# A change to a kernel

A Trainium2 kernel in raw Bass. Each change is traced through the code before it is run; then its result is given, and at the end why.

## The inputs

From the reference program:

~~~python
kernel_name = 'mk_perceiver_d2_seqx_r8_da69f1'
~~~

The reference program's inputs, by name, type and shape:

~~~text
x: float32 [2, 128, 128]
ctx_1024: float32 [2, 2048, 128]
mask_Bx1xSxS2_ff0: float32 [2, 1, 128, 2048]
L0_xattn_wq: float32 [128, 16, 8]
L0_xattn_wk: float32 [128, 16, 8]
L0_xattn_wv: float32 [128, 16, 8]
L0_xattn_wo: float32 [16, 8, 128]
L0_attn_W_dq: float32 [64, 128]
L0_attn_W_uq: float32 [128, 64]
L0_attn_W_dkv: float32 [64, 128]
L0_attn_W_uk: float32 [128, 64]
L0_attn_W_uv: float32 [128, 64]
L0_attn_W_o: float32 [128, 128]
L0_ffn_W: float32 [8, 128, 128]
L0_ffn_b: float32 [8, 128]
L0_ffn_logits: float32 [8]
L0_ffn_u: float32 [8]
L1_xattn_Wq: float32 [128, 128]
L1_xattn_Wk: float32 [128, 128]
L1_xattn_Wv: float32 [128, 128]
L1_xattn_Wo: float32 [128, 128]
L1_xattn_bo: float32 [128]
L1_attn_attn_w: float32 [384, 128]
L1_attn_attn_b: float32 [384]
L1_attn_out_w: float32 [128, 128]
L1_attn_out_b: float32 [128]
L1_ffn_router_weight: float32 [16, 128]
L1_ffn_e_bias: float32 [16]
L1_ffn_gate_w: float32 [16, 64, 128]
L1_ffn_up_w: float32 [16, 64, 128]
L1_ffn_down_w: float32 [16, 128, 64]
L1_ffn_sh_gate_w: float32 [128, 128]
L1_ffn_sh_up_w: float32 [128, 128]
L1_ffn_sh_down_w: float32 [128, 128]
~~~

## The kernel

This version passes the check below. Parts that the changes do not touch are left out, as marked.

~~~python
from contextlib import ExitStack
import numpy as np
import concourse.bass as bass
from concourse import mybir
F32 = mybir.dt.float32
BF16 = mybir.dt.bfloat16
U16 = mybir.dt.uint16
U32 = mybir.dt.uint32
I32 = mybir.dt.int32
ALU = mybir.AluOpType
ACT = mybir.ActivationFunctionType
AX = mybir.AxisListType
P = 128
B = 2
H = 16
HD = P // H
SK = 2048
NP = H // 2
NN = NP * B
KB = SK // P
PARTS = 3
# ... lines 22 to 28 left out
VP = 32
# ... lines 30 to 38 left out
U = 4
# ... lines 40 to 66 left out
SUF_BANK = 2
X_UNIT = (9, 11, 12, 13, 14)
# ... lines 69 to 74 stand in the diff
            return ctx.enter_context(nc.sbuf_tensor(name, shape, dt))
        sems = {}
        def S(name):
            if name not in sems:
                sems[name] = ctx.enter_context(nc.semaphore(name))
            return sems[name]
        bank = ctx.enter_context(nc.psum_tensor("bank", [P, 8, 512], F32))
        kscr = nc.dram_tensor("k_scratch", (2, B, PARTS, H, HD, SK), BF16, kind="Internal").ap()
# ... lines 83 to 89 left out
        selq = sb("selq", [P, 2 * PARTS * P], BF16)
        selk = sb("selk", [4 * HD, PARTS * P], BF16)
        rep = sb("rep", [PARTS * E, FB * P], BF16)
        ident_b = sb("ident_b", [P, P], BF16)
# ... lines 94 to 98 left out
        q_rows = sb("q_rows", [P, NP, B * P], BF16)
        q_rest = sb("q_rest", [P, B * P])
        q_parts = sb("q_parts", [P, PARTS, B * P], BF16)
        q_exp = [sb(f"q_exp{i}", [P, P], BF16) for i in range(2)]
        mx = [sb(f"mx{i}", [P, 4, 2]) for i in range(2)]
        negm = [sb(f"negm{i}", [P, 2]) for i in range(2)]
# ... lines 105 to 111 stand in the diff
        st = sb("st", [P, B, 6])
        mv = sb("mv", [P, B, 2])
        ve = sb("ve", [P, B])
# ... lines 115 to 118 left out
        xn = sb("xn", [P, B, P])
        xnT = sb("xnT", [P, B * P])
# ... lines 121 to 123 left out
        v32 = halves[:, :, 4 * P:4 * P + H * VP].rearrange("p b (h w) -> p b h w", h=H)
# ... lines 125 to 128 left out
        q_s = sb("q_s", [P, B, P])
        k_s = sb("k_s", [P, B, P])
# ... lines 131 to 133 left out
        e_fill = sb("e_fill", [P, B, H])
        o_fill = sb("o_fill", [P, B, H, VW])
# ... lines 136 to 141 stand in the diff
        v_eff = sb("v_eff", [64, P])
        wk_eff = sb("wk_eff", [P, P])
        wv_eff = sb("wv_eff", [P, P])
# ... lines 145 to 169 left out
        combT = sb("combT", [PARTS * E, B * P], BF16)
# ... lines 171 to 175 left out
        def B_(k, w=P):
            return wB[:, PK_B[k]:PK_B[k] + w]
        def C_(k):
            return wC[:, PK_C[k]:PK_C[k] + P]
        def R_(k, w=P):
            return wR[0:1, PK_R[k]:PK_R[k] + w]
        ident = A_("ident")
        ones_row = R_("ones")
        sel_o = B_("sel_o", 128)
# ... lines 185 to 187 left out
        WO = [A_("wo0"), B_("wo1")]
        o_sums, l_sums = bank[:, 6, 2 * P:3 * P], bank[:, 6, 3 * P:4 * P]
        x_out = bank[:, 6, P:2 * P]
        def norms(ph):
            return NORMS.index(ph) + 1
        def turns(ph):
            return sum(p not in ("n1a", "n4a") for p in NORMS[:NORMS.index(ph) + 1])
        def rows_of(ph, b):
            return sum(len(HALVES.get(p, (0, 1))) for p in NORMS[:NORMS.index(ph)]) + HALVES.get(ph, (0, 1)).index(b) + 1
# ... lines 197 to 206 stand in the diff
        def r_bank(k):
            return (5, 6, 3, 2)[k]
# ... lines 209 to 212 left out
        def load_head(eng, l, p, b, u, a):
            for kp in range(PARTS):
                times = K_TIMES[kp]
                row = a * HOFF + K_BASE[kp]
                src = kscr[l, b, kp, p * 2 + a:p * 2 + a + 1, :, :].rearrange("h d t -> (h d) t")
                src = src.unsqueeze(1).to_broadcast([HD, times, SK])
                eng.dma_start(kpair[u][row:row + times * HD, :], src).then_inc(S(f"k_loaded{u}"), 16)
        block = ctx.enter_context(nc.Block())
        @block.sync
        def _(sp):
            sp.dma_start(wA[:, 0:PK_A1_W], packA[:, 0:PK_A1_W]).then_inc(S("in_A"), 16)
            sp.dma_start(ctxT_s[:, 0:1024], ctxT[:, 0:1024]).then_inc(S("in_ctx0"), 16)
            sp.dma_start(wA[:, PK_A1_W:PK_A_W], packA[:, PK_A1_W:PK_A_W]).then_inc(S("in_A2"), 16)
            sp.dma_start(ctxT_s[:, 1024:2048], ctxT[:, 1024:2048]).then_inc(S("in_ctx1"), 16)
            sp.dma_start(selq[:, :].bitcast(U16), selq_d).then_inc(S("in_selq"), 16)
            for b in range(B):
                sp.dma_start(mask_s[:, b, :], mask[b, 0, :, :]).then_inc(S(f"in_mask{b}"), 16)
# ... lines 230 to 232 left out
            def store_k(l, b, half):
                sp.wait_ge(S("k_low"), 8 * l + 4 * b + 2 * half + 2)
                t = half * SK // 2
                for kp in range(PARTS):
                    sp.dma_start(kscr[l, b, kp, :, :, t:t + SK // 2],
                                 kparts[:, kp, b * SK + t:b * SK + t + SK // 2]).then_inc(S(f"k_stored{b}"), 16)
            def load_k(l, p, b, u):
                for a in range(2):
                    load_head(sp, l, p, b, u, a)
            def cross_k(l, n):
# ... lines 243 to 249 stand in the diff
            sp.wait_ge(S("k_ones"), U - 1)
            cross_k(0, 1)
            sp.dma_start(wB[:, 0:PK_B1_W], packB[:, 0:PK_B1_W]).then_inc(S("in_C"), 16)
            sp.dma_start(wC[:, :], packC).then_inc(S("in_C"), 16)
            cross_k(0, 2)
            sp.dma_start(wB[:, PK_B1_W:PK_B_W], packB[:, PK_B1_W:PK_B_W]).then_inc(S("in_B"), 16)
# ... lines 256 to 264 left out
            sp.dma_start(wM[:, :], packM).then_inc(S("in_M"), 16)
            sp.dma_start(rep[:, :].bitcast(U16), rep_d).then_inc(S("in_M"), 16)
            sp.dma_start(cm[:, :, :, :].rearrange("p t c k -> p (t c k)").bitcast(U16), cm_d).then_inc(S("in_M"), 16)
# ... lines 268 to 280 left out
            sp.wait_ge(S("y_ready"), 2)
            sp.dma_start(out.rearrange("b t d -> t b d"), x).then_inc(S("out_done"), 16)
            sp.wait_ge(S("out_done"), 16)
        @block.gpsimd
        def _(pool):
# ... lines 286 to 293 left out
            def clear_v(b):
                pool.wait_ge(S("pv_done"), 4 * NP * (b + 1))
                pool.memset(v32[:, b, :, :], 0.0).then_inc(S("v32_zero"), 1)
# ... lines 297 to 308 stand in the diff
                    .then_inc(S("v_biased"), 1)
# ... lines 310 to 314 left out
            def split_q():
                q = slice(P, 2 * P)
                pool.wait_ge(S("q_full"), 2)
                pool.tensor_tensor(q_rest[:, q], q_rest[:, q], q_parts[:, 0, q], ALU.subtract).then_inc(S("q_pool"), 1)
                pool.wait_ge(S("q_pool"), 1)
                pool.tensor_copy(q_parts[:, 1, q], q_rest[:, q]).then_inc(S("q_pool"), 1)
# ... lines 321 to 339 left out
            def cross(l):
                g0 = NN * l
                for i in range(4 - K_LATE[l]):
                    split_k(l, i)
                for n in range(NN):
                    g = g0 + n
# ... lines 346 to 352 stand in the diff
                        .then_inc(S("m_rows"), 1)
                    if n < K_LATE[l]:
                        split_k(l, 4 - K_LATE[l] + n)
                    if l == 0 and n == 5:
                        pool.memset(s_neg[:, :, :], 0.0).then_inc(S("neg_zero"), 1)
                    if l == 0 and n == 9:
                        clear_v(0)
                    if n == 10:
                        norm(("n1a", "n4a")[l])
                    if n == 14:
                        expand_q(l, 0)
# ... lines 364 to 366 left out
            pool.tensor_copy(ident_b[:, :], ident).then_inc(S("idents"), 1)
# ... lines 368 to 390 left out
        def _(act):
# ... lines 392 to 394 left out
            def link(ins):
                chain[0] += 1
                ins.then_inc(S("act_link"), 1)
                act.wait_ge(S("act_link"), chain[0])
            def copy(dst, src, scale=1.0):
                return act.activation(dst, src, ACT.Copy, scale=scale)
# ... lines 401 to 416 left out
            def half_q(l, b, src):
                if l:
                    act.wait_ge(S("bq_s"), 1)
                    return act.activation(q_s[:, b, :], src, ACT.Identity, bias=bq_s[:, :], scale=SCALE)
                return copy(q_s[:, b, :], src, SCALE)
            def half_k(l, b, src):
                if l:
                    return act.activation(k_s[:, b, :], src, ACT.Identity, bias=B_("bk", 1))
                return copy(k_s[:, b, :], src)
            def half_v(l, b, src):
                act.wait_ge(S("v32_ones"), b + 1)
                return copy(v32[:, b, :, 0:HD], src.rearrange("p (h d) -> p h d", d=HD))
            def query(l):
                act.wait_ge(S("q_proj"), l + 1)
                copy(q_parts[:, 0, :], bank[:, 1, 0:256], SCALE).then_inc(S("q_high"), 1)
            def put_rows(l, k):
                act.wait_ge(S("q_placed"), l + 1)
                copy(q_rows[:, 2 * k:2 * k + 2, :], bank[:, Q_BANK[k], :].rearrange("p (i q) -> p i q", i=2)) \
                    .then_inc(S("q_rows"), 1)
# ... lines 436 to 479 stand in the diff
                        stage_k(0, i)
                        prep_v(0, 4 + i)
                else:
                    act.wait_ge(S("q_proj"), 3)
                    copy(q_parts[:, 0, P:2 * P], x_out, SCALE).then_inc(S("q_full"), 1)
                    copy(q_rest[:, P:2 * P], x_out, SCALE).then_inc(S("q_full"), 1)
# ... lines 486 to 510 stand in the diff
            def self_attention(l):
                def exp_fill(b):
                    act.wait_ge(S("s_neg"), 2 * l + b + 1)
                    act.activation(e_fill[:, b, :].rearrange("p (g j) -> p g j", g=4),
                                   s_max_of(b), ACT.Exp,
                                   bias=B_("fill", 1)).then_inc(S("e_fill"), 1)
                def exp_group(b, g):
                    act.wait_ge(S("st_done"), 8 * l + 4 * b + g + 1)
                    act.activation(s_sb[:, 4 * b + g, :], bank[:, S_BANK[b][g], :], ACT.Exp).then_inc(S("s_exp"), 1)
                def flat(b):
                    act.wait_ge(S("pv_self"), 8 * l + 4 * b + 4)
                    copy(o_flat[:, b, :], bank[:, PV_BANK[b], :]).then_inc(S("o_flat2"), 1)
# ... lines 523 to 526 left out
                half_k(l, 1, bank[:, 4, 0:P]).then_inc(S("k_s"), 1)
                half_q(l, 1, bank[:, 5, 0:P]).then_inc(S("q_s"), 1)
# ... lines 529 to 618 left out
        def _(dve):
            chain = [0]
            def link(ins):
                chain[0] += 1
                ins.then_inc(S("dve_link"), 1)
                dve.wait_ge(S("dve_link"), chain[0])
# ... lines 625 to 639 left out
            def rows(ph):
# ... lines 641 to 647 left out
                for b in bs:
                    V.tensor_scalar(xn[:, b, :], x[:, b, :], mv[:, b, 0:1], rstd[:, b:b + 1],
                                    ALU.subtract, ALU.mult).then_inc(S("norm_xn"), 1)
# ... lines 651 to 660 left out
                rows(ph)
# ... lines 662 to 679 stand in the diff
                dve.wait_ge(S("k_high"), k + 1)
# ... lines 681 to 704 left out
            def cross(l):
                g0 = NN * l
                def maxima(n, w):
                    dve.wait_ge(S("a_done"), 4 * (g0 + n) + w + 1)
                    V.tensor_reduce(mx[n % 2][:, w, :], bank[:, 2 * (w % 2):2 * (w % 2) + 2, :], AX.X, ALU.max) \
                        .then_inc(S("max_done"), 1)
                def negate(n):
                    dve.wait_ge(S("max_done"), 4 * (g0 + n + 1))
                    if g0 + n >= 2:
                        dve.wait_ge(S("m_rows"), g0 + n - 1)
                    V.tensor_reduce(negm[n % 2][:, :], mx[n % 2][:, :, :].rearrange("p w a -> p a w"), AX.X, ALU.max,
                                    negate=True).then_inc(S("neg_done"), 1)
                if l:
                    dve.wait_ge(S("q_placed"), 2)
                    V.tensor_copy(q_rows[:, 4:8, 0:P].rearrange("p (g i) q -> p g i q", g=2),
                                  bank[:, 4:6, 0:2 * P].rearrange("p g (i q) -> p g i q", i=2)).then_inc(S("q_rows2"), 1)
# ... lines 721 to 737 stand in the diff
                        add_bias(biases[:, 0, :], lambda: dve.wait_ge(S("in_bias"), 16))
                        V.tensor_scalar(bq_s[:, :], B_("bq", 1), SCALE, None, ALU.mult).then_inc(S("bq_s"), 1)
# ... lines 740 to 748 stand in the diff
                        rows(("n1a", "n4a")[l])
# ... lines 750 to 757 stand in the diff
            def self_attention(l, within=None):
                def s_max(b, i):
                    if i == 0:
                        dve.wait_ge(S("sa_done"), 2 * l + b + 1)
                    if l == 0 and b == 0 and i == 0:
                        dve.wait_ge(S("neg_zero"), 1)
                    last = V.tensor_reduce(s_max_of(b)[:, 2 * i:2 * i + 2, :],
                                           bank[:, S_BANK[b][2 * i]:S_BANK[b][2 * i] + 2, :].rearrange("p g (j k) -> p g j k", j=4),
                                           AX.X, ALU.max, negate=True)
# ... lines 767 to 930 left out
        def _(pe):
            T = nc.tensor
            def mm(out_, lhsT, rhs, start=True, stop=True, **kw):
                return T.matmul(out_, lhsT=lhsT, rhs=rhs, start=start, stop=stop, **kw)
# ... lines 935 to 973 left out
            def group(g):
                return slice(32 * g, 32 * g + 32)
# ... lines 976 to 985 left out
            def half_query(b, o, c=0):
                pe.wait_ge(S("norm_xnT"), turns(("n3a", "n3b")[b]))
                mm(bank[:, o, c:c + P], WQ[1], xnT[:, b * P:(b + 1) * P]).then_inc(S("q_proj"), 1)
            def half_turn(ph, out_):
                b = HALVES[ph][0]
                pe.wait_ge(S("norm_xn"), rows_of(ph, b))
                T.transpose(out_, xn[:, b, :], ident).then_inc(S("norm_xnTp"), 1)
            def half_ff(ph, b, o):
                pe.wait_ge(S("norm_xnT"), turns(ph))
                mm(bank[:, o, 0:P], xnT[:, b * P:(b + 1) * P], wsel[:, :]).then_inc(S("ff_out"), 1)
            def half_place():
                for i in range(2):
                    for s in range(PARTS):
                        for g in range(4):
                            r = slice(32 * g, 32 * g + 32)
                            c = (i * PARTS + s) * P
                            last = mm(bank[:, Q_BANK[g], i * P:(i + 1) * P], selq[r, c:c + P], q_parts[r, s, 0:P],
# ... lines 1003 to 1017 stand in the diff
                        for g in range(4):
                            r = slice(32 * g, 32 * g + 32)
                            o = (i * PARTS + s) * P
                            last = mm(bank[:, Q_BANK[g], i * 256:(i + 1) * 256], selq[r, o:o + P],
                                      q_parts[r, s, :], start=(s == 0), stop=(s == PARTS - 1))
# ... lines 1023 to 1083 stand in the diff
                    elif w == 0:
                        pe.wait_ge(S(f"k_loaded{n % U}"), K_LOADS * 16 * ((g0 + n) // U + (n % U > 0)))
                    if 4 * (g0 + n) + w >= 2:
                        pe.wait_ge(S("max_done"), 4 * (g0 + n) + w - 1)
                def a_head(n, w, a):
# ... lines 1089 to 1092 left out
                    if masked:
                        last = mm(o, ident, mask_s[:, n // NP, keys], start=False)
                    return last
                def b_unit(n, j):
# ... lines 1097 to 1120 stand in the diff
                            last = mm(bank[row:row + VW, 7, n % 4 * P:(n % 4 + 1) * P], v_all[l][:, n // NP, 4 * k + t, n % NP * 2 + a, :],
                                      probs[:, 2 * (k % 2) + a, t * P:(t + 1) * P],
# ... lines 1123 to 1138 stand in the diff
                    if l and i == 1:
                        pe.wait_ge(S("k_staged"), 7)
# ... lines 1141 to 1148 left out
                    if l == 0 and i == 0:
                        pe.wait_ge(S("v_copied"), 4)
# ... lines 1151 to 1162 left out
                    elif l == 0 and i == 5:
                        prep_v(0, 7)
                if l == 0:
                    pe.wait_ge(S("k_staged"), 4)
# ... lines 1167 to 1195 stand in the diff
                            prep_k(1, k1_at[n, k])
                        if k:
                            pv_group(n, k - 1)
                        elif n:
                            pv_group(n - 1, 3)
                pv_group(NN - 1, 3)
                pe.wait_ge(S("max_done"), g0 * 4 + 4 * NN)
# ... lines 1203 to 1206 left out
                sums(1)
            def self_attention(l):
# ... lines 1209 to 1215 stand in the diff
                                  kexp[group(g), b, :, :].rearrange("p j k -> p (j k)"), start=False)
                    last.then_inc(S("sa_done"), 1)
                def neg_rows(b):
                    pe.wait_ge(S("s_neg"), 2 * l + b + 1)
                    for j in range(4):
                        last = T.transpose(bank[:, S_BANK[b][3], j * P:(j + 1) * P],
                                           s_neg[:, b, j * P:(j + 1) * P], ident)
                    last.then_inc(S("neg_t"), 1)
                def later(b, groups):
                    pe.wait_ge(S("s_neg"), 2 * l + b + 1)
                    if 3 in groups:
# ... lines 1227 to 1233 stand in the diff
                           qexp[group(g), b, :, :].rearrange("p j q -> p (j q)"), start=False, stop=False)
                def subtract(b):
                    for g in range(4):
                        mm(bank[:, S_BANK[b][g], :], ones_sq[group(g), :],
                           s_row[group(g), b, :, :].rearrange("p j q -> p (j q)"), start=False) \
# ... lines 1239 to 1245 stand in the diff
                                  s_sb[:, 4 * b + g, t * P:(t + 1) * P])
                    last.then_inc(S("pv_self"), 1)
                def back(b):
                    pe.wait_ge(S("o_flat2"), l + 1) if b else pe.wait_ge(S("o_flat"), l + 1)
                    for g in range(4):
                        last = T.transpose(bank[:, BACK_BANK[b], g * P:(g + 1) * P], o_flat[:, b, g * P:(g + 1) * P], ident)
# ... lines 1252 to 1259 stand in the diff
                    keep_clock(6, 6)
# ... lines 1261 to 1263 left out
                T.transpose(bank[:, 4, P:2 * P], xn[:, 1, :], ident).then_inc(S("norm_xnTp"), 1)
                keep_clock(6, 2)
                pe.wait_ge(S("norm_xnT"), turns(ph))
                mm(bank[:, 4, 0:P], wk, xnT[:, P:2 * P])
# ... lines 1268 to 1276 stand in the diff
                scores(1)
# ... lines 1278 to 1291 left out
                if l:
                    pe.wait_ge(S("v_biased"), 2)
# ... lines 1294 to 1426 left out
def constants():
    one = np.uint16(0x3F80)
    selq = np.zeros((P, 2, PARTS, P), np.uint16)
# ... lines 1430 to 1439 left out
    sel_o = np.zeros((P, 2, 2, 32), np.float32)
    for t in range(4):
        for half in range(2):
# ... lines 1443 to 1465 left out
def kernel(**inp):
# ... lines 1467 to 1469 left out
    cm, fill, upper, selq, selk, kone, sel_o, hsel, qsel, rep = constants()
    x = f["x"]
    ident = np.eye(P, dtype=np.float32)
    packA = np.concatenate([x[0], x[1], f["L0_xattn_wk"].reshape(P, P), ident, f["L0_xattn_wq"].reshape(P, P),
                            f["L0_xattn_wv"].reshape(P, P), by_tile(f["L0_xattn_wo"].reshape(P, P)), kone], axis=1)
    aw = f["L1_attn_attn_w"].reshape(H, 3, HD, P)
# ... lines 1476 to 1494 left out
    for name, a in ins.items():
        a = np.ascontiguousarray(a)
        arrays["in_" + name] = a
        args.append(nc.dram_tensor("in_" + name, a.shape, mybir.dt.from_np(a.dtype), kind="ExternalInput").ap())
# ... lines 1499 to 1502 left out
~~~

## The check

Each version is built for the chip and then run in the instruction-level simulator with its race detector on. The run must end, and the outputs must be finite and agree with the reference within bounds. A version can fail by a data race, a semaphore race, a deadlock, NaN or inf, wrong values, a read of memory that it has not written, or a refusal by the build. The simulator fills memory that was never written with NaN and refuses most reads of bytes that still belong to an earlier tile.

## Change 1, to the kernel above

~~~diff
--- before.py
+++ after.py
@@ -69,6 +69,29 @@
 TAKES = {4: (0, 4), 8: (4, 8), 12: (8, 12), 15: (12, 15)}
 N_TAKES = len(TAKES) + 1
 PIECES = (0, 2, 4, 6)
+FOLDS = (0, 1, 2)
+RING_BANK = (4, 5, 6)
+def ring_slots():
+    slots = {}
+    for l in range(2):
+        last = [(l, "q", 0)]
+        for n in range(NN):
+            for k in range(4):
+                if k == 3 and n + 1 < NN:
+                    last.append((l, "q", n + 1))
+                last += [(l, "b", n, 2 * k), (l, "b", n, 2 * k + 1)]
+                if k == 1 and n in FOLDS and l == 0:
+                    last.append((l, "fold", n))
+                if k == 1 and n in PIECES and l == 1:
+                    last.append((l, "piece", n))
+                if k == 1 and n == NP:
+                    last.append((l, "sums", 0))
+                if k == 1 and n in X_UNIT:
+                    last.append((l, "x", n))
+        first = len(slots)
+        slots.update({key: (first + i, RING_BANK[i % 3]) for i, key in enumerate(last)})
+    return slots
+SLOT = ring_slots()
 def perceiver_kernel(nc, packA, packB, packC, packR, packM, ffnW, ffnb, mask, ctxT, selq_d, selk_d, rep_d, cm_d, out):
     with ExitStack() as ctx:
         def sb(name, shape, dt=F32):
@@ -105,7 +128,6 @@
         m_rows = [sb(f"m_rows{i}", [P, P], BF16) for i in range(2)]
         probs = sb("probs", [P, 4, 512])
         o_all = sb("o_all", [P, NP, P])
-        ol_sb = sb("ol_sb", [P, 2 * P])
         o_rec = sb("o_rec", [P, P])
         oT = sb("oT", [P, B * P])
         x = wA[:, 0:B * P].rearrange("p (b d) -> p b d", b=B)
@@ -136,6 +158,7 @@
         s_rec = sb("s_rec", [P, B, H])
         att = sb("att", [P, B, P])
         attT = sb("attT", [P, B * P])
+        xo, ol_sb = att[:, 0, :], attT
         w_g = sb("w_g", [P, P])
         w_gT = sb("w_gT", [P, P])
         k_effT = sb("k_effT", [64, P])
@@ -197,10 +220,12 @@
         def span(ph):
             bs = HALVES.get(ph, (0, 1))
             return slice(bs[0], bs[-1] + 1)
+        def slot_no(*key):
+            return SLOT[key][0] + 1
+        def slot_bank(*key):
+            return bank[:, SLOT[key][1], :]
         def takes(l, n):
             return N_TAKES * l + sum(u <= n for u in TAKES)
-        def x_before(l, n):
-            return len(X_UNIT) * l + sum(u < n for u in X_UNIT)
         def s_max_of(b):
             v = s_neg[:, b, :].rearrange("p (j r) -> p j r", j=4)[:, :, 0:P]
             return v.rearrange("p j (g r) -> p g j r", r=32)[:, :, :, 0]
@@ -243,7 +268,8 @@
                 if n % NP == (l == 0 and n < NP):
                     sp.wait_ge(S(f"k_stored{n // NP}"), 16 * 2 * PARTS * (l + 1))
                 if l or n >= U:
-                    sp.wait_ge(S("b_done"), 8 * (NN * l + n - U + 1))
+                    g = NN * l + n - U
+                    sp.wait_ge(S("slot_full"), slot_no(g // NN, "b", g % NN, 7))
                 load_k(l, n % NP, n // NP, n % U)
             store_k(0, 0, 0)
             store_k(0, 0, 1)
@@ -297,12 +323,18 @@
                 pool.wait_ge(S("v32_zero"), b + 1)
                 pool.memset(v32[:, b, :, HD:HD + 1], 1.0).then_inc(S("v32_ones"), 1)
             def expand_q(l, b):
-                pool.wait_ge(S("q_s"), 2 * l + b + 1)
+                if b:
+                    pool.wait_ge(S("q_s"), l + 1)
+                else:
+                    pool.wait_ge(S("slot_free"), slot_no(l, "x", 12))
                 pool.tensor_tensor(qexp[:, b, :, :], q_s[:, b, :].unsqueeze(1).to_broadcast([P, 4, P]),
                                    B_("hsel", 4).unsqueeze(2).to_broadcast([P, 4, P]), ALU.mult) \
                     .then_inc(S("qexp"), 1)
             def bias_v(b):
-                pool.wait_ge(S("v32"), 2 + b + 1)
+                if b:
+                    pool.wait_ge(S("v32"), 2)
+                else:
+                    pool.wait_ge(S("slot_free"), slot_no(1, "x", 14))
                 pool.wait_ge(S("in_bias"), 16)
                 v = v32[:, b, :, 0:HD]
                 pool.tensor_tensor(v, v, biases[:, 1, :].rearrange("p (h d) -> p h d", h=H), ALU.add) \
@@ -346,7 +378,7 @@
                     m3 = m_rows[n % 2][:, :].rearrange("q (a r) -> q a r", a=2)
                     pool.wait_ge(S("neg_done"), g + 1)
                     if g >= 2:
-                        pool.wait_ge(S("qe_rows"), g - 1)
+                        pool.wait_ge(S("slot_full"), slot_no((g - 2) // NN, "q", (g - 2) % NN))
                     pool.tensor_copy(m3[:, :, HR], negm[n % 2][:, :]).then_inc(S("m_high"), 1)
                     pool.wait_ge(S("m_high"), g + 1)
                     pool.tensor_tensor(m3[:, :, HR + 1], negm[n % 2][:, :], m3[:, :, HR], ALU.subtract) \
@@ -436,44 +468,58 @@
             def cross(l):
                 g0 = NN * l
                 def put_qe(n):
-                    act.wait_ge(S("qe_rows"), g0 + n + 1)
-                    copy(q_exp[n % 2][:, :], bank[:, 6, 0:P]).then_inc(S("qe_put"), 1)
+                    act.wait_ge(S("slot_full"), slot_no(l, "q", n))
+                    copy(q_exp[n % 2][:, :], slot_bank(l, "q", n)[:, 0:P]).then_inc(S("slot_free"), 1)
                 def take_o(first, end):
                     act.wait_ge(S("pv_done"), 4 * (g0 + end))
-                    if l or first >= NP:
-                        act.wait_ge(S("o_summed"), 2 * l + first // NP)
+                    if first >= NP:
+                        act.wait_ge(S("slot_full"), slot_no(l, "sums", 0))
+                    elif l:
+                        act.wait_ge(S("o_summed"), l)
                     a, w = first % NP, end - first
                     copy(o_all[:, a:a + w, :], bank[:, 7, first % 4 * P:(first % 4 + w) * P]
                          .rearrange("p (u q) -> p u q", q=P)).then_inc(S("o_taken"), 1)
                 def take_sums():
-                    act.wait_ge(S("o_summed"), 2 * l + 1)
-                    copy(ol_sb[:, :], bank[:, 6, 2 * P:4 * P]).then_inc(S("ol_taken"), 1)
+                    act.wait_ge(S("slot_full"), slot_no(l, "sums", 0))
+                    if l:
+                        act.wait_ge(S("o_first"), l)
+                    copy(ol_sb[:, :], slot_bank(l, "sums", 0)[:, 0:2 * P]).then_inc(S("slot_free"), 1)
                 def exp_unit(n, j):
-                    act.wait_ge(S("b_done"), 8 * (g0 + n) + j + 1)
+                    act.wait_ge(S("slot_full"), slot_no(l, "b", n, j))
                     if j % 2 == 0 and 4 * (g0 + n) + j // 2 >= 2:
                         act.wait_ge(S("pv_done"), 4 * (g0 + n) + j // 2 - 1)
-                    act.activation(probs[:, j % 4, :], bank[:, 4 + j % 2, :], ACT.Exp).then_inc(S("exp_done"), 1)
+                    act.activation(probs[:, j % 4, :], slot_bank(l, "b", n, j), ACT.Exp).then_inc(S("slot_free"), 1)
                 def take_x(n):
-                    act.wait_ge(S("x_made"), x_before(l, n) + 1)
-                    if n == 11:
-                        copy(xnT[:, 0:P], x_out, -0.5).then_inc(S("x_taken"), 1)
+                    act.wait_ge(S("slot_full"), slot_no(l, "x", n))
+                    src = slot_bank(l, "x", n)[:, 0:P]
+                    if n == 9:
+                        last = copy(xo[:, :], src)
+                    elif n == 11:
+                        last = copy(xnT[:, 0:P], src, -0.5)
                     elif n == 12:
-                        half_q(l, 0, x_out).then_inc(S("q_s"), 1)
+                        last = half_q(l, 0, src)
                     elif n == 13:
-                        half_k(l, 0, x_out).then_inc(S("k_s"), 1)
+                        last = half_k(l, 0, src)
                     else:
-                        half_v(l, 0, x_out).then_inc(S("v32"), 1)
-                def fold(step):
-                    act.wait_ge(S("fold_p"), step)
-                    if step == 1:
-                        copy(v_eff[:, :], bank[0:64, 7, P:2 * P])
-                        copy(w_gT[:, :], bank[:, 7, 2 * P:3 * P])
-                        copy(w_g[:, :], bank[:, 7, 3 * P:4 * P]).then_inc(S("fold_c"), 1)
-                    elif step == 2:
-                        copy(k_effT[:, :], bank[0:64, 6, P:2 * P])
-                        copy(wv_eff[:, :], bank[:, 6, 2 * P:3 * P]).then_inc(S("fold_c"), 1)
+                        last = half_v(l, 0, src)
+                    last.then_inc(S("slot_free"), 1)
+                def take_pieces(n):
+                    act.wait_ge(S("slot_full"), slot_no(l, "piece", n))
+                    copy(q_rows[:, n:n + 2, P:2 * P], slot_bank(l, "piece", n)[:, 0:2 * P]
+                         .rearrange("p (i q) -> p i q", i=2)).then_inc(S("slot_free"), 1)
+                def take_fold(n):
+                    act.wait_ge(S("slot_full"), slot_no(l, "fold", n))
+                    made = slot_bank(l, "fold", n)
+                    if n == 0:
+                        copy(v_eff[:, :], made[0:64, 0:P])
+                        copy(w_gT[:, :], made[:, P:2 * P])
+                        last = copy(w_g[:, :], made[:, 2 * P:3 * P])
+                    elif n == 1:
+                        copy(k_effT[:, :], made[0:64, 0:P])
+                        last = copy(wv_eff[:, :], made[:, P:2 * P])
                     else:
-                        copy(wk_eff[:, :], x_out).then_inc(S("fold_c"), 1)
+                        last = copy(wk_eff[:, :], made[:, 0:P])
+                    last.then_inc(S("slot_free"), 1)
                 k1_after = {(14, 7): 0, (15, 2): 1, (15, 4): 2, (15, 6): 3}
                 if l == 0:
                     for i in range(4):
@@ -486,25 +532,21 @@
                     for c in range(4, 8):
                         prep_v(l, c)
                 put_qe(0)
-                if l == 0:
-                    fold(1)
                 for n in range(NN):
                     for j in range(8):
+                        if j == 6 and n + 1 < NN:
+                            put_qe(n + 1)
                         exp_unit(n, j)
                         if j == 1 and n in TAKES:
                             take_o(*TAKES[n])
-                        if j == 4 and n == NP:
+                        if j == 3 and n in FOLDS and l == 0:
+                            take_fold(n)
+                        if j == 3 and n in PIECES and l == 1:
+                            take_pieces(n)
+                        if j == 3 and n == NP:
                             take_sums()
-                        if j == 3 and n in X_UNIT and n != 9:
+                        if j == 3 and n in X_UNIT:
                             take_x(n)
-                        if l and j == 3 and n in PIECES:
-                            act.wait_ge(S("q_piece"), n // 2 + 1)
-                            copy(q_rows[:, n:n + 2, P:2 * P], bank[:, 6, P:3 * P].rearrange("p (i q) -> p i q", i=2)) \
-                                .then_inc(S("q_pieced"), 1)
-                        if l == 0 and j == 3 and n < 2:
-                            fold(n + 2)
-                        if j == 5 and n + 1 < NN:
-                            put_qe(n + 1)
                         if l == 0 and (n, j) in k1_after:
                             prep_k(1, k1_after[n, j])
                 take_o(NN - 1, NN)
@@ -662,18 +704,21 @@
             def add_out(l, b, src):
                 link(V.tensor_tensor(x[:, b, :], src, x[:, b, :], ALU.add))
             def expand_k(l, b):
-                dve.wait_ge(S("k_s"), 2 * l + b + 1)
+                if b:
+                    dve.wait_ge(S("k_s"), l + 1)
+                else:
+                    dve.wait_ge(S("slot_free"), slot_no(l, "x", 13))
                 V.tensor_tensor(kexp[:, b, :, :], k_s[:, b, :].unsqueeze(1).to_broadcast([P, 4, P]),
                                 B_("hsel", 4).unsqueeze(2).to_broadcast([P, 4, P]), ALU.mult).then_inc(S("kexp"), 1)
             def divide(l, b):
                 if b:
-                    dve.wait_ge(S("o_summed"), 2 * l + 2)
+                    dve.wait_ge(S("o_summed"), l + 1)
                 else:
-                    dve.wait_ge(S("ol_taken"), l + 1)
+                    dve.wait_ge(S("slot_free"), slot_no(l, "sums", 0))
                 V.reciprocal(o_rec[:, :], l_sums if b else ol_sb[:, P:2 * P]).then_inc(S("o_rec"), 1)
                 dve.wait_ge(S("o_rec"), B * l + b + 1)
                 V.tensor_tensor(oT[:, b * P:(b + 1) * P], o_sums if b else ol_sb[:, 0:P], o_rec[:, :], ALU.mult) \
-                    .then_inc(S("o_div"), 1)
+                    .then_inc(S("o_div" if b else "o_first"), 1)
             def prep_k(l, c):
                 k = 4 * l + c
                 cols = slice(c * 512, (c + 1) * 512)
@@ -721,17 +766,15 @@
                 for w in range(4):
                     maxima(0, w)
                 negate(0)
-                for w in range(2):
+                for w in range(3):
                     maxima(1, w)
                 for n in range(NN):
                     if n + 1 < NN:
-                        maxima(n + 1, 2)
                         maxima(n + 1, 3)
+                        negate(n + 1)
                     elif l == 0:
                         prep_k(1, 1)
                         prep_k(1, 2)
-                    if n + 1 < NN:
-                        negate(n + 1)
                     if l == 0 and n == 2:
                         choose()
                     if l and n == 4:
@@ -740,9 +783,8 @@
                     if n == 8:
                         divide(l, 0)
                     elif n == 9:
-                        dve.wait_ge(S("x_made"), x_before(l, n) + 1)
-                        V.tensor_tensor(x[:, 0, :], x_out, x[:, 0, :], ALU.add).then_inc(S("x_taken"), 1)
-                        dve.wait_ge(S("x_taken"), 2 * l + 1)
+                        dve.wait_ge(S("slot_free"), slot_no(l, "x", n))
+                        link(V.tensor_tensor(x[:, 0, :], xo[:, :], x[:, 0, :], ALU.add))
                         stats(0)
                         variance(("n1a", "n4a")[l])
                     elif n == 10:
@@ -750,8 +792,8 @@
                     elif n == 13:
                         expand_k(l, 0)
                     if n + 2 < NN:
-                        maxima(n + 2, 0)
-                        maxima(n + 2, 1)
+                        for w in range(3):
+                            maxima(n + 2, w)
                     elif l == 0:
                         prep_k(1, 0 if n + 1 < NN else 3)
                 divide(l, 1)
@@ -1003,15 +1045,16 @@
                                       start=(s == 0), stop=(s == PARTS - 1))
                 last.then_inc(S("q_placed"), 1)
             def place_pieces(p):
+                pe.wait_ge(S("slot_free"), slot_no(1, "piece", p) - 3)
                 if p == 0:
                     pe.wait_ge(S("q_split2"), 1)
                 r = slice(p // 2 * 32, p // 2 * 32 + 32)
                 for i in range(2):
                     for s in range(PARTS):
                         c = (i * PARTS + s) * P
-                        last = mm(bank[:, 6, (1 + i) * P:(2 + i) * P], selq[r, c:c + P], q_parts[r, s, P:2 * P],
+                        last = mm(slot_bank(1, "piece", p)[:, i * P:(i + 1) * P], selq[r, c:c + P], q_parts[r, s, P:2 * P],
                                   start=(s == 0), stop=(s == PARTS - 1))
-                last.then_inc(S("q_piece"), 1)
+                last.then_inc(S("slot_full"), 1)
             def place_q():
                 for i in range(2):
                     for s in range(PARTS):
@@ -1023,61 +1066,50 @@
                 last.then_inc(S("q_placed"), 1)
             def cross(l, masked):
                 g0 = NN * l
-                def wait_x(n):
-                    taken = [u for u in X_UNIT if u < n]
-                    if l or taken:
-                        pe.wait_ge(S("x_taken"), 2 * l + sum(u in (9, 11) for u in taken))
-                    if 12 in taken:
-                        pe.wait_ge(S("q_s"), 2 * l + 1)
-                    if 13 in taken:
-                        pe.wait_ge(S("k_s"), 2 * l + 1)
-                    if 14 in taken:
-                        pe.wait_ge(S("v32"), 2 * l + 1)
+                def slot_ready(*key):
+                    if slot_no(*key) > slot_no(l, "q", 0) + 2:
+                        pe.wait_ge(S("slot_free"), slot_no(*key) - 3)
                 def make_x(n):
                     wq, wk, wv = weights_self(l)
+                    out_ = slot_bank(l, "x", n)[:, 0:P]
+                    slot_ready(l, "x", n)
                     if n == 9:
-                        pe.wait_ge(S("o_div"), 2 * l + 1)
-                        last = mm(x_out, oT[:, 0:P], WO[l])
+                        pe.wait_ge(S("o_first"), l + 1)
+                        last = mm(out_, oT[:, 0:P], WO[l])
                     elif n == 11:
                         pe.wait_ge(S("norm_xn"), rows_of(("n1a", "n4a")[l], 0))
-                        last = T.transpose(x_out, xn[:, 0, :], ident)
+                        last = T.transpose(out_, xn[:, 0, :], ident)
                     elif n == 12:
-                        last = mm(x_out, wq, xnT[:, 0:P])
+                        pe.wait_ge(S("slot_free"), slot_no(l, "x", 11))
+                        last = mm(out_, wq, xnT[:, 0:P])
                     elif n == 13:
-                        last = mm(x_out, wk, xnT[:, 0:P])
+                        last = mm(out_, wk, xnT[:, 0:P])
                     else:
-                        last = mm(x_out, xnT[:, 0:P], wv)
-                    last.then_inc(S("x_made"), 1)
-                def fold(step):
-                    if step == 1:
+                        last = mm(out_, xnT[:, 0:P], wv)
+                    last.then_inc(S("slot_full"), 1)
+                def fold(n):
+                    out_ = slot_bank(0, "fold", n)
+                    slot_ready(0, "fold", n)
+                    if n == 0:
                         pe.wait_ge(S("in_C"), 32)
-                        pe.wait_ge(S("v_copied"), 7)
-                        mm(bank[0:64, 7, P:2 * P], B_("w_uv", 64), B_("w_oT"))
-                        mm(bank[:, 7, 2 * P:3 * P], C_("w_uqT"), C_("w_dq"))
-                        last = mm(bank[:, 7, 3 * P:4 * P], C_("w_dq"), C_("w_uqT"))
-                    elif step == 2:
-                        pe.wait_ge(S("fold_c"), 1)
-                        mm(bank[0:64, 6, P:2 * P], B_("w_uk", 64), w_gT[:, :])
-                        last = mm(bank[:, 6, 2 * P:3 * P], C_("w_dkv"), v_eff[:, :])
+                        mm(out_[0:64, 0:P], B_("w_uv", 64), B_("w_oT"))
+                        mm(out_[:, P:2 * P], C_("w_uqT"), C_("w_dq"))
+                        last = mm(out_[:, 2 * P:3 * P], C_("w_dq"), C_("w_uqT"))
+                    elif n == 1:
+                        pe.wait_ge(S("slot_free"), slot_no(0, "fold", 0))
+                        mm(out_[0:64, 0:P], B_("w_uk", 64), w_gT[:, :])
+                        last = mm(out_[:, P:2 * P], C_("w_dkv"), v_eff[:, :])
                     else:
-                        pe.wait_ge(S("fold_c"), 2)
-                        last = mm(x_out, C_("w_dkv"), k_effT[:, :])
-                    last.then_inc(S("fold_p"), 1)
+                        pe.wait_ge(S("slot_free"), slot_no(0, "fold", 1))
+                        last = mm(out_[:, 0:P], C_("w_dkv"), k_effT[:, :])
+                    last.then_inc(S("slot_full"), 1)
                 def put_exp(n):
+                    out_ = slot_bank(l, "q", n)[:, 0:P]
+                    slot_ready(l, "q", n)
                     pe.wait_ge(S("m_rows"), g0 + n + 1)
-                    if g0 + n:
-                        pe.wait_ge(S("qe_put"), g0 + n)
-                    if l == 0 and 1 <= n < 3:
-                        pe.wait_ge(S("fold_c"), n + 1)
-                    if n == NP + 1:
-                        pe.wait_ge(S("ol_taken"), l + 1)
-                    if n - 1 in X_UNIT:
-                        wait_x(n)
-                    if l and n - 1 in PIECES:
-                        pe.wait_ge(S("q_pieced"), (n - 1) // 2 + 1)
-                    mm(bank[:, 6, 0:P], m_rows[n % 2][:, :], ident_b[:, :], stop=False)
-                    mm(bank[:, 6, 0:P], ident_b[:, :], q_rows[:, n % NP, (n // NP) * P:(n // NP + 1) * P], start=False) \
-                        .then_inc(S("qe_rows"), 1)
+                    mm(out_, m_rows[n % 2][:, :], ident_b[:, :], stop=False)
+                    mm(out_, ident_b[:, :], q_rows[:, n % NP, (n // NP) * P:(n // NP + 1) * P], start=False) \
+                        .then_inc(S("slot_full"), 1)
                 def a_ready(n, w):
                     if g0 + n == 0:
                         pe.wait_ge(S("k_first"), w + 1)
@@ -1097,24 +1129,21 @@
                     k, a = j // 2, j % 2
                     rows = slice(a * HOFF, (a + 1) * HOFF)
                     if j == 0:
-                        pe.wait_ge(S("qe_put"), g0 + n + 1)
+                        pe.wait_ge(S("slot_free"), slot_no(l, "q", n))
                     if n == 0 and j < 2:
                         pe.wait_ge(S("v_copied"), 8 * (l + 1))
-                    if 8 * (g0 + n) + j >= 2:
-                        pe.wait_ge(S("exp_done"), 8 * (g0 + n) + j - 1)
+                    slot_ready(l, "b", n, j)
                     for t in range(4):
                         c = 4 * k + t
-                        o = bank[:, 4 + j % 2, t * P:(t + 1) * P]
+                        o = slot_bank(l, "b", n, j)[:, t * P:(t + 1) * P]
                         last = mm(o, kpair[n % U][rows, c * P:(c + 1) * P], q_exp[n % 2][rows, :], stop=not masked)
                         if masked:
                             last = mm(o, mask_s[:, n // NP, c * P:(c + 1) * P], ident, start=False)
-                    last.then_inc(S("b_done"), 1)
+                    last.then_inc(S("slot_full"), 1)
                 def pv_group(n, k):
                     if k == 0 and g0 + n and (n == 0 or n in TAKES):
                         pe.wait_ge(S("o_taken"), takes(l, n))
-                    if k == 0 and g0 + n == 0:
-                        pe.wait_ge(S("fold_c"), 1)
-                    pe.wait_ge(S("exp_done"), 8 * (g0 + n) + 2 * k + 2)
+                    pe.wait_ge(S("slot_free"), slot_no(l, "b", n, 2 * k + 1))
                     for t in range(4):
                         for a in range(2):
                             row = (2 * a + t % 2) * 32
@@ -1123,16 +1152,25 @@
                                       start=(k == 0 and t < 2), stop=(k == KB // 4 - 1 and t >= 2))
                     last.then_inc(S("pv_done"), 1)
                 def sums(b):
+                    out_ = bank[:, 6, 2 * P:4 * P] if b else slot_bank(l, "sums", 0)[:, 0:2 * P]
+                    if b == 0:
+                        slot_ready(l, "sums", 0)
                     if l == 0:
                         pe.wait_ge(S("in_B"), 16)
                     pe.wait_ge(S("o_taken"), N_TAKES * (l + 1) if b else takes(l, NP))
-                    for i, out_ in enumerate((o_sums, l_sums)):
+                    for i in range(2):
                         for half in range(2):
                             c = (2 * i + half) * 32
                             for g in range(4):
-                                last = mm(out_[group(g), :], sel_o[:, c:c + 32], o_all[:, 4 * half + g, :],
+                                last = mm(out_[group(g), i * P:(i + 1) * P], sel_o[:, c:c + 32], o_all[:, 4 * half + g, :],
                                           start=(half == 0), stop=(half == 1))
-                    last.then_inc(S("o_summed"), 1)
+                    last.then_inc(S("o_summed" if b else "slot_full"), 1)
+                def ahead(n, k):
+                    if n == 0:
+                        return [[(1, 2)], [(1, 3)], [(2, 0)], [(2, 1), (2, 2)]][k]
+                    if k == 0:
+                        return [(n + 1, 3)] if n + 1 < NN else []
+                    return [(n + 2, k - 1)] if n + 2 < NN else []
                 k1_at = {(14, 3): 0, (15, 0): 1, (15, 1): 2, (15, 2): 3}
                 pe.wait_ge(S("q_rows"), 2 + l)
                 for i, (n, w) in enumerate([(0, 0), (0, 1), (0, 2), (0, 3), (1, 0), (1, 1)]):
@@ -1167,29 +1205,29 @@
                 else:
                     pe.wait_ge(S("q_full"), 2)
                     pe.wait_ge(S("k_staged"), 8)
+                if l == 0:
+                    pe.wait_ge(S("v_copied"), 7)
+                else:
+                    pe.wait_ge(S("v_copied"), 8 + 7)
                 put_exp(0)
-                if l == 0:
-                    fold(1)
                 for n in range(NN):
                     for k in range(4):
-                        an, aw = (n + 1, 2 + k) if k < 2 else (n + 2, k - 2)
                         if k == 3 and n + 1 < NN:
                             put_exp(n + 1)
                         b_unit(n, 2 * k)
-                        if an < NN:
+                        for an, aw in ahead(n, k):
                             a_ready(an, aw)
                             a_head(an, aw, 1)
                             a_head(an, aw, 0).then_inc(S("a_done"), 1)
                         b_unit(n, 2 * k + 1)
+                        if k == 1 and n in FOLDS and l == 0:
+                            fold(n)
+                        if k == 1 and n in PIECES and l == 1:
+                            place_pieces(n)
                         if k == 1 and n == NP:
                             sums(0)
-                        if l and k == 1 and n in PIECES:
-                            place_pieces(n)
                         if k == 1 and n in X_UNIT:
-                            wait_x(n)
                             make_x(n)
-                        if l == 0 and k == 1 and n < 2:
-                            fold(n + 2)
                         if l == 0 and (n, k) in k1_at:
                             if n + 1 < NN:
                                 pe.wait_ge(S("max_done"), 4 * NN)
@@ -1209,7 +1247,8 @@
                 wq, wk, wv = weights_self(l)
                 ph = ("n1b", "n4b")[l]
                 def scores(b):
-                    pe.wait_ge(S("q_s"), 2 * l + b + 1)
+                    if b:
+                        pe.wait_ge(S("q_s"), l + 1)
                     pe.wait_ge(S("kexp"), 2 * l + b + 1)
                     for g in range(4):
                         last = mm(bank[:, S_BANK[b][g], :], q_s[group(g), b, :],
@@ -1227,7 +1266,8 @@
                         pe.wait_ge(S("s_row"), 2 * l + b + 1)
                     mask(b, 1, groups)
                 def turned(b, groups):
-                    pe.wait_ge(S("k_s"), 2 * l + b + 1)
+                    if b:
+                        pe.wait_ge(S("k_s"), l + 1)
                     pe.wait_ge(S("qexp"), 2 * l + b + 1)
                     for g in groups:
                         mm(bank[:, S_BANK[b][g], :], k_s[group(g), b, :],
@@ -1239,7 +1279,10 @@
                             .then_inc(S("st_done"), 1)
                 def values(b, g):
                     if g == 0:
-                        pe.wait_ge(S("v_biased"), b + 1) if l else pe.wait_ge(S("v32"), b + 1)
+                        if l:
+                            pe.wait_ge(S("v_biased"), b + 1)
+                        elif b:
+                            pe.wait_ge(S("v32"), 1)
                     pe.wait_ge(S("s_exp"), 8 * l + 4 * b + g + 1)
                     for t in range(4):
                         last = mm(bank[t * 32:(t + 1) * 32, PV_BANK[b], g * P:(g + 1) * P], v32[:, b, 4 * g + t, :],
@@ -1252,8 +1295,7 @@
                     last.then_inc(S("o_back"), 1)
                 scores(0)
                 keep_clock(7, 4)
-                pe.wait_ge(S("v32"), 2 * l + 1)
-                pe.wait_ge(S("o_div"), 2 * l + 2)
+                pe.wait_ge(S("o_div"), l + 1)
                 mm(bank[:, 5, 0:P], oT[:, P:2 * P], WO[l]).then_inc(S("o_out"), 1)
                 if l == 0:
                     prep_v(1, 0)
@@ -1268,9 +1310,9 @@
                 mm(bank[:, 5, 0:P], wq, xnT[:, P:2 * P]).then_inc(S("k_self"), 1)
                 mm(bank[:, 6, 0:P], xnT[:, P:2 * P], wv).then_inc(S("v_self"), 1)
                 neg_rows(0)
-                pe.wait_ge(S("k_s"), 2 * l + 2)
-                pe.wait_ge(S("q_s"), 2 * l + 2)
-                pe.wait_ge(S("v32"), 2 * l + 2)
+                pe.wait_ge(S("k_s"), l + 1)
+                pe.wait_ge(S("q_s"), l + 1)
+                pe.wait_ge(S("v32"), l + 1)
                 if l == 0:
                     pe.wait_ge(S("v_copied"), 8 + 1)
                 mask(1, 0, range(4))
~~~

### Trace

1. Hunks in order.
 - `ring_slots()` numbers every user of banks 4, 5, 6 per layer; `ol_sb` is dropped, then aliased onto `attT`, with `xo` on `att[:, 0, :]`.
 - `slot_no` and `slot_bank` replace `x_before`; the `kpair` reload waits on `slot_full`.
 - GpSimd: `expand_q`, `bias_v` and the `m_rows` guard use the new semaphores.
 - ScalarE: `put_qe`, `take_*` and `exp_unit` all increment `slot_free`; `put_qe(n+1)` moves to just before `j == 6`.
 - VectorE: `divide`, `expand_k`, the order of `maxima`, and the x add from `xo`.
 - TensorE: every ring producer increments `slot_full`; `ahead` reorders the A units; folds leave bank 7; `q_s`, `k_s`, `v32`, `o_div` and `o_summed` count once per layer.

2. Does each producer and consumer follow the numbering? Table: q0; per n: b0 b1, b2 b3, then fold, piece, sums or x, then b4 b5, q(n+1), b6 b7. TensorE runs `put_exp(0)`, then `put_exp(n + 1)` at `k == 3` ahead of `b_unit(n, 6)`, with extras after b3. ScalarE runs `put_qe(0)`, `put_qe(n + 1)` ahead of `exp_unit(n, 6)`, and extras at `j == 3`. No n has two extras in one layer: 0, 1, 2 folds; 0, 2, 4, 6 pieces; 8 sums; 9, 11 to 14 x. The orders agree.

3. Counts. Layer 0: 16 q + 128 b + 3 + 1 + 5 = 153; layer 1: 16 + 128 + 4 + 1 + 5 = 154. Each semaphore has one incrementing engine, so a count names one instruction: `slot_full` only TensorE, `slot_free` only ScalarE.

4. Does `slot_no(*key) - 3` protect the bank? Slot index s uses bank s%3 and was last used by s-3, whose number is slot_no-3. The first waiting slot in layer 0 is b2, number 4, waiting for 1, the copy of q0 from bank 4. In layer 1 numbers 154 to 156 skip the wait, so older users of those banks matter.

5. First slots. Slot 0 of each layer writes bank 4, where q formerly wrote bank 6. Before it stand `v_copied` 7 or 15. `b_unit` still waits `8 * (l + 1)` for banks 5 and 6. Which bank holds the eighth prepared V chunk is in left-out lines, so whether 7 suffices for bank 4 is not decided by printed text. In layer 1 VectorE reads banks 4 and 5 into `q_rows`; `put_exp(0)` waits on `m_rows`, which follows `neg_done` from a later VectorE instruction. ScalarE's read of `x_out` is covered by `pe.wait_ge(S("q_full"), 2)`.

6. End of ring. Index 152 is bank 6: in layer 0 it is the last b7, in layer 1 b6. `sums(1)` writes bank 6. `pv_group(NN - 1, 3)` waits `slot_free` for b7 of n = 15 first, so the read is over.

7. A units. The initial list ends with (1,1). `ahead` gives n=0: (1,2), (1,3), (2,0), (2,1), (2,2); n=1: (2,3), (3,0), (3,1), (3,2); n=13: (14,3), (15,0..2); n=14: (15,3). VectorE: (0,0..3), (1,0..2), then (n+1,3), negate, (n+2,0..2). Both run in increasing order. Unit 6 waits `max_done` 5; VectorE has reduced units 0 to 4 without needing unit 6. At n=0, k=3, unit 10 needs unit 8 reduced, and unit 8 was issued at k=2.

8. Can the ring deadlock against `probs`? The exp of pair u needs P·V through u-2, issued at the end of step u-1. At step u, b(2k) needs at most the even half of pair u-1 with an extra between, and b(2k+1) at most its odd half; pair u-1 needs P·V through u-3, issued in step u-2. `put_exp(n+1)` waits `m_rows`, whose last A unit was issued at k=0 (k=1 for n=0). No cycle.

9. Side work. At n=8 VectorE performs (9,3) and negate(9), then `divide` waits for sums. TensorE's `sums(0)` needs `o_taken`, which ScalarE supplies at j=1 after pv(7,3), issued at k=0. `put_exp(9)` needs only negate(9), done before `divide`. At n=9 `make_x` waits `o_first`, given at VectorE's n=8; VectorE waits x9 after negate(10), and TensorE's (11,1) needs only (10,3). At n=13 `expand_k` waits x13 after negate(14); TensorE reaches `make_x(13)` needing (14,2), reduced at n=12. GpSimd issues `m_rows` for n=14 before `expand_q`. These all advance.

10. Aliases. `take_sums` writes `attT` at n=8; VectorE reads it before `o_first`, for which TensorE waits at x9, long before self attention writes it. In layer 1 the write follows `slot_full` and waits `o_first` 1. `xo` is read by a linked add following `slot_free`, so `stats(0)` sees finished x.

11. Removed waits. Bank 7 no longer holds folds, so losing `fold_c` before `pv_group(0,0)` is harmless; that group follows `v_copied` 8. Fold chaining keeps waits on folds 0 and 1. For batch 0, `scores`, `turned` and layer 0 `values` lose explicit waits, but TensorE has already waited `slot_free` for b7 of n = 15, beyond x12 to x14. `q_s`, `k_s` and `v32` are now raised only by batch 1: l+1 fits. `o_div` and `o_summed` at l+1 fit `divide(l, 1)` and `sums(1)`; `take_o` in layer 1 waits `o_summed` 1, as required. Hidden waits on retired names cannot be examined.

12. Accumulation. The Trainium skill's PSUM page says a first matmul clears bits across its bank and quadrants. Within a slot each group closes before the next starts in the same quadrants: `sums` finishes i=0 before i=1, and pieces finish all three parts per i. Sharing a bank among q, x and pieces is gone.

13. Forecast: a pass. The riskiest new access is `put_exp(0)` into bank 4, closed as far as the print shows by `v_copied` 7 or 15 with the `m_rows` chain; if the eighth V chunk used bank 4, a data race would come first.

Verdict before the run: it passes the check (chance of passing: 80 in 100).

### Result

The version passed the check. It also gave the right result on a Trainium2 chip.

## Why change 1 passed

A near version was refused by the build:

~~~text
AssertionError: ran out of SBUF while allocating tensor combT (dt.bfloat16[48, 256]); need 512B, have 256B (base=229088, top=229344)
  line 1541, in kernel: perceiver_kernel(nc, *args, out)
  line 194, in perceiver_kernel: combT = sb("combT", [PARTS * E, B * P], BF16)
  line 98, in sb: return ctx.enter_context(nc.sbuf_tensor(name, shape, dt))
~~~

From that version to this one (the hunks that bear on the fault; 4 others are left out):

~~~diff
--- before.py
+++ after.py
@@ -129,7 +129,5 @@
         probs = sb("probs", [P, 4, 512])
         o_all = sb("o_all", [P, NP, P])
-        ol_sb = sb("ol_sb", [P, 2 * P])
         o_rec = sb("o_rec", [P, P])
-        xo = sb("xo", [P, P])
         oT = sb("oT", [P, B * P])
         x = wA[:, 0:B * P].rearrange("p (b d) -> p b d", b=B)
@@ -161,4 +159,5 @@
         att = sb("att", [P, B, P])
         attT = sb("attT", [P, B * P])
+        xo, ol_sb = att[:, 0, :], attT
         w_g = sb("w_g", [P, P])
         w_gT = sb("w_gT", [P, P])
~~~

The version holds because the copied sums and the x9 copy got a place without new SBUF. `xo, ol_sb = att[:, 0, :], attT` reuses buffers that already exist, and the separate `ol_sb` is deleted. The near version declared `ol_sb` (256 fp32, 1024 B per partition) and `xo` (128 fp32, 512 B). Its build stopped at `combT`: "need 512B, have 256B". Dropping both frees 1536 B, so by this count 1792 B stand at `combT`, of which 512 B are used. Lines after it are left out, but the build accepted them. The deciding rule, that allocations must not reach past `top=229344`, comes from the message.

The alias is safe only by order. `take_sums` writes `attT` after `slot_full` for the sums, and in layer 1 also after `act.wait_ge(S("o_first"), l)`. VectorE reads it in `divide(l, 0)`, and TensorE waits for `o_first` before x9. The add from `xo` waits for x9's `slot_free`. How self attention fills `att` and `attT` is in left-out lines.

The ring itself holds because producers and consumers follow the order of `ring_slots()`, and `slot_ready` (in `place_pieces` a wait of its own) waits for slot number minus 3, the last user of that bank. The first three slots of a layer skip that wait and rest on the waits before them. The near version was never run, since its build stopped first.

The trace in hindsight. Steps 2 to 4 and 7 to 8 carried the forecast: their slot order, the 153 and 154 counts, and the A unit numbers recount correctly. Step 10 checked the aliases for order, but no step weighed the SBUF space they save, where the near version failed.

Step 9 is false in "`put_exp(9)` needs only negate(9)": `slot_ready` also makes it wait for the sums slot's `slot_free`, three slots earlier. That release does not depend on the same layer's `divide`, so the conclusion stands.

Step 1 is false in two details. `take_o` is one of the `take_*` functions, but it increments `o_taken`, not `slot_free`. The table also does not number every user of banks 4, 5 and 6: `sums(1)` writes bank 6 outside it, as step 6 says. Neither changes the counts.

Step 5 rested on left-out lines for the eighth V chunk and bank 4; the pass shows no race reported there. Step 11's hidden waits on retired names caused no hang.

To carry over. When a change adds staging buffers to a kernel whose SBUF is nearly full, count bytes per partition, and where a buffer is aliased instead, check the waits between its old readers and the new write.
